# Two transformer layers: linear attention, feed-forward, causal softmax attention, spectral mixing

A Trainium2 kernel in raw Bass, and a series of changes to it. Each change is traced through the code, then its result is given.

The activations stay in `x_all` in SBUF, and each engine runs its own queue, ordered against the others only by semaphores. `phases` streams 16 groups through four software-pipelined phases (feed-forward, linear attention, feed-forward, spectral). `batches` then runs causal softmax attention over 32 batches of eight head pairs: two batches are written out, a loop covers 2 to 29, and two close it. The work passes through fixed PSUM banks: `BANK_QK` for queries and keys, banks 1 to 4 for scores, `BANK_T` and `BANK_Y` for transposed probabilities and outputs, and `BANK_X` for projections and spectral work. Several matmul operands are split into high and low parts, and every bank handover is a count on a semaphore such as `pTb_ready` or `v_ready`.

## The inputs

The reference program's inputs, by name, type and shape:

~~~text
L0_attn_x: float32 [32, 256, 128]
L0_attn_Wq: float32 [128, 128]
L0_attn_bq: float32 [128]
L0_attn_Wd: float32 [128, 32]
L0_attn_bd: float32 [32]
L0_attn_Wu: float32 [32, 256]
L0_attn_bu: float32 [256]
L0_attn_Wo: float32 [128, 128]
L0_attn_bo: float32 [128]
L0_ffn_weight: float32 [128, 128]
L0_ffn_aux_weight1: float32 [128, 128]
L0_ffn_aux_weight2: float32 [128, 128]
L0_ffn_bias: float32 [128]
L1_attn_Q: float32 [64, 128, 16]
L1_attn_K: float32 [64, 128, 16]
L1_attn_V: float32 [64, 128, 16]
L1_attn_W: float32 [128, 64, 16]
L1_ffn_w_freq_real: float32 [128, 128]
L1_ffn_w_freq_imag: float32 [128, 128]
L1_ffn_bias: float32 [128]
~~~

## The kernel

This version passes the check below. Parts that the changes do not touch are left out, as marked.

~~~python
import concourse.bass as bass
import numpy as np
from concourse import mybir
from contextlib import ExitStack
F32 = mybir.dt.float32
F32R = mybir.dt.float32r
BF16 = mybir.dt.bfloat16
ALU = mybir.AluOpType
ACT = mybir.ActivationFunctionType
AX = mybir.AxisListType
B, T, D = 32, 256, 128
P = 128
TILES = B * T // P
BT = T // P
G = 16
GT = TILES // G
GB = B // G
GW = GT * D
H0, R = 16, 32
E0 = D // H0
H, DQ, DV = 16, 64, 64
PAIRS = H // 2
EPS = 1e-5
Z_EPS = 1e-6
MASKED = -3.0e38
SCORE_SCALE = 1.0 / D
OUT_SCALE = 1.0 / H
LEAD = 5
class Count:
    def __init__(self, i, step=1, base=0):
        self.i, self.step, self.base = i, step, base
    def __add__(self, n):
        return Count(self.i, self.step, self.base + n)
    __radd__ = __add__
    def __sub__(self, n):
        return self + -n
    def __mul__(self, n):
        return Count(self.i, self.step * n, self.base * n)
    __rmul__ = __mul__
def count(n):
    return n.i * n.step + n.base if isinstance(n, Count) else n
def phases(eng, plan, early={}):
    def turn(stages, t):
        for lead, f in stages:
            if 0 <= t + lead < G:
                f(t + lead, (t + lead) % 2)
    last = (G - LEAD) // 2
    before = []
    for stages in plan:
        for t in range(-LEAD, 2):
            if t < 0:
                turn(before, G + t)
            if t in early and not before:
                early[t]()
            turn(stages, t)
        with eng.Fori(1, last) as i:
            for j in range(2):
                for lead, f in stages:
                    f(Count(i, 2, j + lead), (j + lead) % 2)
        for t in range(2 * last, G - LEAD):
            turn(stages, t)
        before = stages
    for t in range(G - LEAD, G):
        turn(before, t)
def batches(eng, batch, loop):
    batch(0, 0, first=True)
    batch(1, 1)
    with loop(1, B // 2 - 1) as i:
        for j in range(2):
            batch(Count(i, 2, j), j)
    batch(B - 2, 0)
    batch(B - 1, 1, last=True)
def has_batch(b):
    return isinstance(b, Count) or b < B
def above_0(n):
    return isinstance(n, Count) or n > 0
def build(nc, x, Wq, bq, Wd, bd, Wu, bu, Wo, bo, W1, W2, W3, ffn_bias, Q, K, V, W, w_re, w_im, fft_bias, dft, out):
    ctx = ExitStack()
    with ctx:
        def sb(name, shape, dt=F32):
            return ctx.enter_context(nc.sbuf_tensor(name, shape, dt))
        def sem(name):
            return ctx.enter_context(nc.semaphore(name))
# ... lines 84 to 93 left out
        BQ, FFN_B, FFT_B, BO_B, KV_B = 0, D, 2 * D, 3 * D, 4 * D
# ... lines 95 to 133 left out
        ps = ctx.enter_context(nc.psum_tensor("ps", [P, 8, 512], F32))
# ... lines 135 to 143 left out
        mm_done = sem("mm_done"); th_ready = sem("th_ready"); x_ready = sem("x_ready")
        q_done = sem("q_done"); kv_done = sem("kv_done"); ek_ready = sem("ek_ready"); eq_ready = sem("eq_ready"); v0_ready = sem("v0_ready"); phi_ready = sem("phi_ready")
        ctx_done = sem("ctx_done"); cbd_ready = sem("cbd_ready"); nd_done = sem("nd_done")
        den_ready = sem("den_ready"); zr_ready = sem("zr_ready"); y0_ready = sem("y0_ready"); y0t_done = sem("y0t_done"); yT0_ready = sem("yT0_ready")
        qk_done = sem("qk_done"); qkhi_ready = sem("qkhi_ready"); qklo_ready = sem("qklo_ready")
        s_done = sem("s_done"); max_ready = sem("max_ready"); exp_ready = sem("exp_ready")
        rinv_ready = sem("rinv_ready"); pn_ready = sem("pn_ready"); pt_done = sem("pt_done")
        pTa_ready = sem("pTa_ready"); pTb_ready = sem("pTb_ready")
        pv_done = sem("pv_done"); y_ready = sem("y_ready")
        v_done = sem("v_done"); v_ready = sem("v_ready"); w_done = sem("w_done")
        xhi_ready = sem("xhi_ready"); xlo_ready = sem("xlo_ready")
        z_stats_done = sem("z_stats_done"); z_mv_ready = sem("z_mv_ready"); z_veps_ready = sem("z_veps_ready")
        z_rstd_ready = sem("z_rstd_ready"); z_xn_ready = sem("z_xn_ready"); z_tr_done = sem("z_tr_done")
        z_xT_ready = sem("z_xT_ready"); out_ready = sem("out_ready"); out_done = sem("out_done")
        block = ctx.enter_context(nc.Block())
        FFN_LOADS, SMALL_LOADS, BIAS_LOADS = 3, 8, 5
        X_LOADS = (0, 2, 5, G)
        def xg(g, t=0, n=GT):
            return x_all[:, bass.ds(count(g * GW + t * D), n * D)]
        def xb(b, t=0, n=BT):
            return x_all[:, bass.ds(count(b * (BT * D) + t * D), n * D)]
        LIN_Q, LIN_KV, LIN_C, LIN_N, LIN_O = 1, 2, 4, 5, 7
        kv = ps[:, LIN_KV:LIN_KV + 2, :].rearrange("p b (t n) -> p (b t) n", n=2 * P)
        num_den = ps[:, LIN_N:LIN_N + 2, :].rearrange("p b (t n) -> p (b t) n", n=2 * P)
        BANK_OUT = 5
        V_BANKS, W_BANKS = (4, 7), (0, 6)
        BANK_QK, BANK_S, BANK_X, BANK_T, BANK_Y = 0, 1, 5, 6, 7
        FIRST_V_BANKS = (BANK_X, BANK_T)
        FFN1, LIN, FFN2, SPEC1 = range(4)
        SOFT = 4 * G
        ACT_TILES = {FFN1: 2, LIN: 2, FFN2: 2, SPEC1: 2}
        X_TURN, LN_TURN, W_TURN, V_TURN, Z_TURN = 2, 4, 3, 6, 6
        def pr_of(p):
            return 0 if p % 2 == 0 else 1 + p % PAIRS // 2 % 2
        W_STEPS = ((0, 6), (6, 12), (12, 16))
        QK_SCALES = (SCORE_SCALE, 1.0)
        @block.sync
        def _(sp):
            def tiles_of(a, b0, b1):
                return a[b0:b1].rearrange("b (t p) d -> p (b t) d", p=P)
            for k, w in enumerate((W1, W2, W3)):
                sp.dma_start(w123_s[:, k, :], w).then_inc(in_ffn, 16)
            for loaded, g0, g1 in zip(in_x, X_LOADS, X_LOADS[1:]):
                if g0 == X_LOADS[2]:
                    for dst, src in ((bd_s[:], bd.unsqueeze(1)), (wd_s[:], Wd), (wu_s[:], Wu), (wq_s[:], Wq), (wo_s[:], Wo),
                                     (wre_s[:], w_re), (wim_s[:], w_im), (dft_s[:].rearrange("p a d -> p (a d)"), dft)):
                        sp.dma_start(dst, src).then_inc(in_small, 16)
                sp.dma_start(x_all[:, g0 * GW:g1 * GW].rearrange("p (t d) -> p t d", d=D), tiles_of(x, g0 * GB, g1 * GB)).then_inc(loaded, 16)
            sp.dma_start(q_raw, Q.rearrange("q d h -> q (d h)")).then_inc(in_qk, 16)
            sp.dma_start(k_raw, K.rearrange("q d h -> q (d h)")).then_inc(in_qk, 16)
            sp.dma_start(v_raw, V.rearrange("q d h -> q (d h)")).then_inc(in_vw, 16)
            sp.dma_start(w_raw, W.rearrange("d v h -> d (v h)")).then_inc(in_vw, 16)
            with sp.Fori(0, G) as i:
                g = Count(i)
                sp.wait_ge(out_ready, count(GB * g + GB))
                sp.dma_start(out[bass.ds(count(g * GB), GB)].rearrange("b (t p) d -> p (b t) d", p=P),
                             xg(g).rearrange("p (t d) -> p t d", d=D)).then_inc(out_done, 16)
            sp.wait_ge(out_done, 16 * G)
        @block.gpsimd
        def _(pool):
# ... lines 204 to 210 left out
            nc.gpsimd.memset(vones[:], 1.0)
            pool.wait_ge(pool_step, 3)
            nc.gpsimd.affine_select(out=ident[:], in_=ident[:], compare_op=ALU.not_equal, fill=1.0, base=0,
                                    pattern=[[-1, P]], channel_multiplier=1).then_inc(pool_const, 1)
# ... lines 215 to 217 left out
            nc.gpsimd.affine_select(out=hm, in_=hm, compare_op=ALU.is_ge, fill=0.0, base=0,
                                    pattern=[[0, GB], [-E0, H0], [0, E0]], channel_multiplier=1).then_inc(pool_step, 1)
            pool.wait_ge(pool_step, 4)
            nc.gpsimd.affine_select(out=hm, in_=hm, compare_op=ALU.is_ge, fill=0.0, base=E0 - 1,
                                    pattern=[[0, GB], [E0, H0], [0, E0]], channel_multiplier=-1).then_inc(pool_const, 1)
            POOL0 = 4
            def inv_std(n, j, w):
                pool.wait_ge(mv_ready, count(n + 1))
                if above_0(n - 1):
                    pool.wait_ge(xn_ready, count(n - 1))
                if w == GT and above_0(n - 1):
                    pool.wait_ge(xn_act_ready, count(n - 1))
                if w == GT:
                    nc.gpsimd.tensor_tensor(neg_mean[:, j, :], mv[:, j, :, 0], minus_1[:], ALU.mult).then_inc(neg_mean_ready, 1)
                nc.gpsimd.tensor_tensor(veps[:, j, 0:w], mv[:, j, 0:w, 1], eps_t[:, 0:w], ALU.add).then_inc(pool_step, 1)
                pool.wait_ge(pool_step, count(n + (POOL0 + 1)))
                nc.gpsimd.tensor_tensor(rstd[:, j, 0:w], veps[:, j, 0:w], half_neg[:, 0:w], ALU.pow).then_inc(rstd_ready, 1)
                if w == GT:
                    pool.wait_ge(rstd_ready, count(n + 1))
                    pool.wait_ge(neg_mean_ready, count(n + 1))
                    nc.gpsimd.tensor_tensor(shift[:, j, :], neg_mean[:, j, :], rstd[:, j, :], ALU.mult).then_inc(shift_ready, 1)
            def g_inv_std(phase):
                return lambda g, j: inv_std(g + phase * G, j, GT)
            phases(pool, [[(5, g_inv_std(phase))] for phase in (FFN1, LIN, FFN2, SPEC1)])
            def scale_probs(n, j, buf):
                pool.wait_ge(rinv_ready, count(n + 1))
                r = rinv[:, j, :].rearrange("p (h q) -> p h q", h=2)
                nc.gpsimd.tensor_tensor(pr[:, buf, :, 0, :], pr[:, buf, :, 0, :],
                                        r[:, :, 0:1].to_broadcast([P, 2, P]), ALU.mult)
                nc.gpsimd.tensor_tensor(pr[:, buf, :, 1:3, :].rearrange("p h b k -> p h (b k)"),
                                        pr[:, buf, :, 1:3, :].rearrange("p h b k -> p h (b k)"),
                                        r[:, :, 1:2].to_broadcast([P, 2, 2 * P]), ALU.mult).then_inc(pn_ready, 1)
            pool.wait_ge(in_vw, 32)
            nc.gpsimd.tensor_copy(w_heads.rearrange("d (h v) -> d h v", h=H),
                                  w_raw.rearrange("d (v h) -> d h v", h=H)).then_inc(w_heads_ready, 1)
            def z_inv_std(b):
                pool.wait_ge(z_mv_ready, count(b + 1))
                if above_0(b):
                    pool.wait_ge(z_xn_ready, count(b))
                nc.gpsimd.tensor_tensor(z_veps[:], z_mv[:, :, 1], eps_t[:, 0:BT], ALU.add).then_inc(z_veps_ready, 1)
                pool.wait_ge(z_veps_ready, count(b + 1))
                nc.gpsimd.tensor_tensor(z_rstd[:], z_veps[:], half_neg[:, 0:BT], ALU.pow).then_inc(z_rstd_ready, 1)
            inv_std(SOFT, 0, BT)
            inv_std(SOFT + 1, 1, BT)
            def batch(b, jb, first=False, last=False):
                for p in range(PAIRS):
                    scale_probs(b * PAIRS + p, p % 2, pr_of(p))
                    if p == LN_TURN and has_batch(b + 2):
                        inv_std(b + (SOFT + 2), jb, BT)
                    if p == Z_TURN and not first:
                        z_inv_std(b - 1)
            batches(pool, batch, pool.Fori)
            z_inv_std(B - 1)
        @block.vector
        def _(dve):
            nc.vector.memset(bias_bf[:], 0.0)
            nc.vector.memset(kvrow[:], 0.0)
            steps = [0]
            def rowstep(ins):
                steps[0] += 1
                ins.then_inc(su_row, 1)
                dve.wait_ge(su_row, count(steps[0]))
            def split(cur, at, n):
                for part in range(3):
                    piece = bias_bf[32 * part:32 * part + 1, at:at + n]
                    rowstep(nc.vector.tensor_copy(piece, cur))
                    if part < 2:
                        nxt = rest[:, part, 0:n]
                        rowstep(nc.vector.tensor_copy(nxt, piece))
                        rowstep(nc.vector.tensor_tensor(nxt, cur, nxt, ALU.subtract))
                        cur = nxt
            def bias_parts():
                dve.wait_ge(in_bias, 16 * BIAS_LOADS)
                nc.vector.tensor_scalar(rows[:, BQ:BQ + D], rows[:, BQ:BQ + D], 1.0, None, ALU.add)
                rowstep(nc.vector.tensor_scalar(rows[:, FFT_B:FFT_B + D], rows[:, FFT_B:FFT_B + D], 0.5, None, ALU.mult))
# ... lines 293 to 324 left out
                def f(g, j):
                    if phase == FFN1 and isinstance(g, int) and g in X_LOADS:
                        dve.wait_ge(in_x[X_LOADS.index(g)], 16)
                    stats(g + phase * G, lambda t: xg(g, t, 1), GT, j, 0 if phase == FFN1 else g + ((phase - 1) * G + 1))
                return f
            def g_norm(phase):
                return lambda g, j: normalise(g + phase * G, lambda t: xg(g, t, 1), GT - ACT_TILES[phase], j)
            def add_tanh(k):
                def f(g, j):
                    dve.wait_ge(th_ready, count(g + (k * G + 1)))
                    nc.vector.scalar_tensor_tensor(out=xg(g), in0=th[:, j, :], scalar=0.5, in1=xg(g),
                                                   op0=ALU.mult, op1=ALU.add).then_inc(x_ready, 1)
                return f
            def add_bank(done, base, bank):
                def f(g, j):
                    dve.wait_ge(done, count(g + (base + 1)))
                    nc.vector.tensor_tensor(xg(g), ps[:, bank(j), :], xg(g), ALU.add).then_inc(x_ready, 1)
                return f
# ... lines 343 to 373 left out
            phases(dve, [[(3, g_norm(FFN1)), (5, g_stats(FFN1)), (0, add_tanh(0))],
# ... lines 375 to 378 left out
                   early={-2: bias_parts, 1: bias_of_keys_values})
            def ln_soft_stats(b, j):
                stats(b + SOFT, lambda t: xb(b, t, 1), BT, j, 4 * G)
            def ln_soft_norm(b, j):
                normalise(b + SOFT, lambda t: xb(b, t, 1), BT, j)
            def x_low(b, j):
                dve.wait_ge(xhi_ready, count(b + 1))
                nc.vector.tensor_tensor(x_lo[:, j, :], ps[:, BANK_X, 0:T], x_hi[:, j, :].bitcast(F32), ALU.subtract).then_inc(xlo_ready, 1)
            def qk_low(n, j):
                dve.wait_ge(qkhi_ready, count(n + 1))
                if above_0(2 * n - 2):
                    dve.wait_ge(s_done, count(2 * n - 2))
                nc.vector.tensor_tensor(qk_lo[:, j].rearrange("p s k -> p (s k)"), ps[:, BANK_QK, :],
                                        qk_hi[:, j].rearrange("p s k -> p (s k)").bitcast(F32), ALU.subtract).then_inc(qklo_ready, 1)
            def mask_scores(n, j):
                if above_0(2 * n - 2):
                    dve.wait_ge(exp_ready, count(2 * n - 2))
                for h in range(2):
                    dve.wait_ge(s_done, count(2 * n + (1 + h)))
                    nc.vector.memset(pause[:, 2 * j + h:2 * j + h + 1], 0.0)
                    for qt in range(2):
                        w = (qt + 1) * P
                        o = ps[:, BANK_S + 2 * j + h, qt * P:qt * P + w]
                        last = nc.vector.tensor_tensor_reduce(o, o, mask[:, T - w:T], -1.0, -MASKED, ALU.add, ALU.min,
                                                              neg_max[:, j, 2 * h + qt:2 * h + qt + 1])
                    last.then_inc(max_ready, 1)
            def inv_sum(n, j):
                dve.wait_ge(exp_ready, count(2 * n + 2))
                if above_0(n - 1):
                    dve.wait_ge(pn_ready, count(n - 1))
                nc.vector.reciprocal(rinv[:, j, :], rsum[:, j, :]).then_inc(rinv_ready, 1)
            def probs_T(n, j):
                dve.wait_ge(pt_done, count(n + 1))
                if above_0(n - 1):
                    dve.wait_ge(pv_done, count(n - 1))
                nc.vector.tensor_copy(pT[:, j].rearrange("p h b q -> p (h b q)")[:, 0:512],
                                      ps[:, BANK_T, :]).then_inc(pTa_ready, 1)
            def add_z(b, w_after=None):
                dve.wait_ge(w_done, count(b + 1 if w_after is None else w_after))
                nc.vector.tensor_tensor(xb(b), ps[:, BANK_X, 0:BT * D], xb(b), ALU.add).then_inc(x_ready, 1)
            def add_spectral(b, w_after):
                dve.wait_ge(w_done, count(w_after))
                nc.vector.tensor_tensor(xb(b), ps[:, BANK_X, BT * D:], xb(b), ALU.add).then_inc(out_ready, 1)
            def z_stats(b):
                dve.wait_ge(x_ready, count(b + (SOFT + 1)))
                nc.vector.memset(pause[:, 6:7], 0.0)
                for t in range(BT):
                    last = nc.vector.bn_stats(z_bst[:, t, :], xb(b, t, 1))
                last.then_inc(z_stats_done, 1)
                dve.wait_ge(z_stats_done, count(b + 1))
                nc.vector.memset(pause[:, 5:6], 0.0)
                for t in range(BT):
                    last = nc.vector.bn_aggr(z_mv[:, t, :], z_bst[:, t, :])
                last.then_inc(z_mv_ready, 1)
            def z_norm(b):
                dve.wait_ge(z_rstd_ready, count(b + 1))
                if above_0(b):
                    dve.wait_ge(z_tr_done, count(b))
                for t in range(BT):
                    last = nc.vector.tensor_scalar(z_xn[:, t * D:(t + 1) * D], xb(b, t, 1), z_mv[:, t, 0:1],
                                                   z_rstd[:, t:t + 1], ALU.subtract, ALU.mult)
                last.then_inc(z_xn_ready, 1)
# ... lines 441 to 447 left out
            def v_low():
                for i in range(2):
                    dve.wait_ge(su_hi, count(4 + i + 1))
                    nc.vector.tensor_tensor(v_lo[:, 512 * i:512 * i + 512], ps[:, V_BANKS[i], :],
                                            v_hi[:, 512 * i:512 * i + 512].bitcast(F32), ALU.subtract).then_inc(su_lo, 1)
            ln_soft_stats(0, 0)
            ln_soft_norm(0, 0)
            ln_soft_stats(1, 1)
            qk_weights_low()
            x_low(0, 0)
            v_low()
            ln_soft_norm(1, 1)
            qk_low(0, 0)
            qk_low(1, 1)
            mask_scores(0, 0)
            mask_scores(1, 1)
            def batch(b, jb, first=False, last=False):
                for p in range(PAIRS):
                    n, j = b * PAIRS + p, p % 2
                    if p == LN_TURN + 3 and has_batch(b + 2):
                        ln_soft_norm(b + 2, jb)
                    inv_sum(n, j)
                    if p == LN_TURN and has_batch(b + 2):
                        ln_soft_stats(b + 2, jb)
                    if p == Z_TURN and not first:
                        z_stats(b - 1)
                    if not (last and p >= PAIRS - 2):
                        qk_low(n + 2, j)
                    if p == 0 and above_0(b - 1):
                        z_norm(b - 2)
                    if p == X_TURN and not last:
                        x_low(b + 1, 1 - jb)
                    if p == W_TURN + 2 and not first:
                        add_z(b - 1)
                        if above_0(b - 1):
                            add_spectral(b - 2, b)
                    if not (first and p == 0):
                        probs_T(n - 1, 1 - j)
                    if p % 2 == 1 and not (last and p == PAIRS - 1):
                        mask_scores(n + 1, 0)
                        mask_scores(n + 2, 1)
            batches(dve, batch, lambda start, end: nc.Fori(start, end, engines=[dve.engine], head_slot={dve.engine: 0}))
            z_norm(B - 2)
            probs_T(B * PAIRS - 1, 1)
            add_spectral(B - 2, B)
            add_z(B - 1, B + 1)
            z_stats(B - 1)
            z_norm(B - 1)
            add_spectral(B - 1, B + 2)
        @block.scalar
        def _(act):
            for done, dst, src in ((in_bias, rows[:, FFN_B:FFN_B + D], ffn_bias.unsqueeze(0)), (in_bias, rows[:, BQ:BQ + D], bq.unsqueeze(0)),
                                   (in_bias, rows[:, FFT_B:FFT_B + D], fft_bias.unsqueeze(0)),
                                   (in_bias, rows[:, BO_B:BO_B + D], bo.unsqueeze(0)), (in_bias, rows[:, KV_B:KV_B + 2 * D], bu.unsqueeze(0))):
                act.dma_start(dst, src).then_inc(done, 16)
            act.wait_ge(su_pe, 1)
            nc.scalar.copy(wt_s[:, 0:2, :].rearrange("p a d -> p (a d)"), ps[:, 0, 0:2 * D]).then_inc(su_ev, 1)
# ... lines 505 to 516 left out
            def qk_weights_high():
                for i in range(4):
                    act.wait_ge(su_pe, count(6 + i))
                    nc.scalar.mul(wqk_hi[:, i // 2, 512 * (i % 2):512 * (i % 2) + 512], ps[:, i, :], QK_SCALES[i // 2]).then_inc(su_hi, 1)
            def v_high():
                for i in range(2):
                    act.wait_ge(su_pe, count(10 + i))
                    nc.scalar.copy(v_hi[:, 512 * i:512 * i + 512], ps[:, V_BANKS[i], :]).then_inc(su_hi, 1)
            def w_out():
                for i in range(2):
                    act.wait_ge(su_pe, count(12 + i))
                    nc.scalar.mul(wz[:, 4 * i:4 * i + 4, :].rearrange("p h d -> p (h d)"), ps[:, W_BANKS[i], :], OUT_SCALE).then_inc(su_ev, 1)
# ... lines 529 to 540 left out
            def xT_out(phase):
                def f(g, j):
# ... lines 543 to 546 left out
                    else:
                        if above_0(g + (phase * G - 1)):
                            act.wait_ge(mm_done, count(g + (phase * G - 1)))
                    nc.scalar.copy(xT[:, j, :], ps[:, 0 if phase == LIN else j, :]).then_inc(xT_ready, 1)
                return f
            def tanh(phase, k):
# ... lines 553 to 558 left out
            def exp_k(g, j):
                act.wait_ge(kv_done, count(g + 1))
                if above_0(2 * g - 1):
                    act.wait_ge(phi_ready, count(2 * g - 1))
                nc.scalar.activation(ek[:], kv[:, :, 0:P], ACT.Exp, bias=-1.0).then_inc(ek_ready, 1)
            def values_lin(g, j):
                if above_0(g):
                    act.wait_ge(ctx_done, count(g))
                nc.scalar.copy(vones[:, :, 0:P], kv[:, :, P:2 * P]).then_inc(v0_ready, 1)
# ... lines 568 to 572 left out
            def y0T_out(g, j):
                act.wait_ge(y0t_done, count(g + 1))
                act.wait_ge(mm_done, count(g + G))
                nc.scalar.copy(yT0[:], ps[:, LIN_C, :]).then_inc(yT0_ready, 1)
            phases(act, [[(2, xT_out(FFN1)), (3, act_norm(FFN1)), (1, tanh(FFN1, 0))],
# ... lines 578 to 580 left out
                   early={0: small_out})
            def x_high(b, j):
                act.wait_ge(tr_done, count(b + (SOFT + 1)))
                if above_0(2 * PAIRS * (b - 1)):
                    act.wait_ge(s_done, count(2 * PAIRS * (b - 1)))
                nc.scalar.copy(x_hi[:, j, :], ps[:, BANK_X, 0:T]).then_inc(xhi_ready, 1)
            def qk_high(n, j):
                act.wait_ge(qk_done, count(n + 1))
                if above_0(2 * n - 2):
                    act.wait_ge(s_done, count(2 * n - 2))
                nc.scalar.copy(qk_hi[:, j].rearrange("p s k -> p (s k)"), ps[:, BANK_QK, :]).then_inc(qkhi_ready, 1)
            def exp_head(n, j, h, buf):
                act.wait_ge(max_ready, count(2 * n + (1 + h)))
                if h == 0:
                    kept = n - 1 if buf == 0 else n - 3
                    if above_0(kept):
                        act.wait_ge(pt_done, count(kept))
                    if above_0(n - 1):
                        act.wait_ge(rinv_ready, count(n - 1))
                for qt in range(2):
                    w = (qt + 1) * P
                    at = 2 * h + qt
                    dst = pr[:, buf, h, 0, :] if qt == 0 else pr[:, buf, h, 1:3, :].rearrange("p b k -> p (b k)")
                    last = nc.scalar.activation(dst, ps[:, BANK_S + 2 * j + h, qt * P:qt * P + w], ACT.Exp,
                                                bias=neg_max[:, j, at:at + 1], scale=-1.0, accum_out=rsum[:, j, at:at + 1])
                last.then_inc(exp_ready, 1)
            def probs_T(n, j):
                act.wait_ge(pt_done, count(n + 1))
                if above_0(n - 1):
                    act.wait_ge(pv_done, count(n - 1))
                nc.scalar.copy(pT[:, j].rearrange("p h b q -> p (h b q)")[:, 512:768], ps[:, BANK_Y, j * T:(j + 1) * T]).then_inc(pTb_ready, 1)
            def values_out(b, j, c, bank=BANK_X):
                act.wait_ge(v_done, count(4 * b + (c + 1)))
                if c == 0:
                    if above_0(PAIRS * (b - 1)):
                        act.wait_ge(pv_done, count(PAIRS * (b - 1)))
                nc.scalar.copy(vv[:, j, c % 2, 512 * (c // 2):512 * (c // 2) + 512], ps[:, bank, :]).then_inc(v_ready, 1)
            def y_out(b, jb, p, first=False):
                act.wait_ge(pv_done, count(b * PAIRS + p))
                if p == 1 and above_0(b - 1):
                    act.wait_ge(w_done, count(b - 1))
                at = jb * PAIRS + p - 1
                if at > 0:
                    nc.scalar.copy(y_ring[:, (at - 1) * T:(at + 1) * T], ps[:, BANK_Y, :]).then_inc(y_ready, 1)
                else:
                    if not first:
                        nc.scalar.copy(yT[:, 1, PAIRS - 1, :], ps[:, BANK_Y, 0:T])
                    nc.scalar.copy(yT[:, 0, 0, :], ps[:, BANK_Y, T:2 * T]).then_inc(y_ready, 1)
            def last_y_out():
                act.wait_ge(pv_done, B * PAIRS)
                nc.scalar.copy(yT[:, 1, PAIRS - 1, :], ps[:, BANK_Y, 0:T]).then_inc(y_ready, 1)
            def z_xT_out(b, w_after=None):
                act.wait_ge(z_tr_done, count(b + 1))
                if above_0(b):
                    act.wait_ge(w_done, count(b + 1 if w_after is None else w_after))
                nc.scalar.copy(z_xT[:], ps[:, BANK_X, T:2 * T]).then_inc(z_xT_ready, 1)
            qk_weights_high()
            x_high(0, 0)
            v_high()
            w_out()
            qk_high(0, 0)
            for c in range(2):
                values_out(0, 0, c, FIRST_V_BANKS[c])
            qk_high(1, 1)
            exp_head(0, 0, 0, 0)
            exp_head(0, 0, 1, 0)
            def batch(b, jb, first=False, last=False):
                for p in range(PAIRS):
                    n, j = b * PAIRS + p, p % 2
                    if p % 2 == 0 and p > 0:
                        y_out(b, jb, p - 1, first)
                    if p == 0 and not first:
                        y_out(b - 1, 1 - jb, PAIRS - 1)
                    if not (last and p >= PAIRS - 2):
                        qk_high(n + 2, j)
                    if p == X_TURN and above_0(b - 1):
                        z_xT_out(b - 2)
                    if p == X_TURN and not last:
                        x_high(b + 1, 1 - jb)
                    if p % 2 == 0:
                        exp_head(n + 1, 1, 0, pr_of(p + 1))
                    if p < 2:
                        values_out(b, jb, p + 2)
                    if p >= V_TURN and not last:
                        values_out(b + 1, 1 - jb, p - V_TURN)
                    if not (first and p == 0):
                        probs_T(n - 1, 1 - j)
                    if p % 2 == 0:
                        exp_head(n + 1, 1, 1, pr_of(p + 1))
                    elif not (last and p == PAIRS - 1):
                        exp_head(n + 1, 0, 0, 0)
                        exp_head(n + 1, 0, 1, 0)
            batches(act, batch, act.Fori)
            y_out(B - 1, 1, PAIRS - 1)
            z_xT_out(B - 2)
            probs_T(B * PAIRS - 1, 1)
            last_y_out()
            z_xT_out(B - 1, B + 1)
        @block.tensor
        def _(pe):
            mm, tr = nc.tensor.matmul, nc.tensor.transpose
            wu_kv = wu_s[:].rearrange("r (h s e) -> r s h e", s=2, e=E0)
            pe.wait_ge(pool_const, 3)
            pe.wait_ge(in_ffn, 16 * FFN_LOADS)
            tr(ps[:, 0, 0:D], w123_s[:, 0, :], ident[:])
            tr(ps[:, 0, D:2 * D], w123_s[:, 1, :], ident[:]).then_inc(su_pe, 1)
            pe.wait_ge(su_ev, 1)
            mm(ps[:, 2, 0:D], wt_s[:, 1, :], w123_s[:, 2, :], start=True, stop=True).then_inc(su_pe, 1)
            pe.wait_ge(su_ev, 2)
            mm(ps[:, 3, 0:D], wt_s[:, 0, :], w23[:], start=True, stop=True).then_inc(su_pe, 1)
            pe.wait_ge(su_ev, 3)
            def small_products():
                pe.wait_ge(in_small, 16 * SMALL_LOADS)
                tr(ps[0:R, 2, 0:D], wd_s[:], ident[:])
                cos, sin, nsin = (dft_s[:, k, :] for k in range(3))
# ... lines 696 to 743 left out
            def bias_rows(at, n):
                return bias_bf[:, at:at + n].unsqueeze(1).to_broadcast([P, 512 // n, n])
# ... lines 746 to 828 left out
            def qk_product(n, p, jb, j):
                of_pair = slice(p * 2 * DQ, (p + 1) * 2 * DQ)
                for s in range(2):
                    o = ps[:, BANK_QK, s * T:(s + 1) * T]
                    mm(o, wqk_hi[:, s, of_pair], x_hi[:, jb, :], start=True, stop=False, skip_group_check=True)
                    mm(o, wqk_hi[:, s, of_pair], x_lo[:, jb, :], start=False, stop=False, skip_group_check=True)
                    last = mm(o, wqk_lo[:, s, of_pair], x_hi[:, jb, :], start=False, stop=True, skip_group_check=True)
                last.then_inc(qk_done, 1)
            def scores(n, jb, j):
                pe.wait_ge(qklo_ready, count(n + 1))
                if above_0(2 * n - 2):
                    pe.wait_ge(exp_ready, count(2 * n - 2))
                for qt in range(2):
                    w = (qt + 1) * P
                    for k, (q, key) in enumerate(((qk_hi, qk_hi), (qk_hi, qk_lo), (qk_lo, qk_hi))):
                        for h in range(2):
                            of_head = slice(h * DQ, (h + 1) * DQ)
                            last = mm(ps[:, BANK_S + 2 * j + h, qt * P:qt * P + w], q[of_head, j, 0, qt * P:(qt + 1) * P],
                                      key[of_head, j, 1, 0:w], start=(k == 0), stop=(k == 2), skip_group_check=True)
                            if qt == 1 and k == 2:
                                last.then_inc(s_done, 1)
            def probs_transpose(n, j, buf, y_calls):
                pe.wait_ge(pn_ready, count(n + 1))
                if above_0(n):
                    pe.wait_ge(pTa_ready, count(n))
                for k in range(6):
                    if k == 4 and above_0(n):
                        pe.wait_ge(pTb_ready, count(n))
                        pe.wait_ge(y_ready, count(y_calls))
                    to = ps[:, BANK_T, k * P:(k + 1) * P] if k < 4 else ps[:, BANK_Y, j * T + (k - 4) * P:j * T + (k - 3) * P]
                    last = tr(to, pr[:, buf, k // 3, k % 3, :], ident[:])
                last.then_inc(pt_done, 1)
            def values(b, j, c, bank=BANK_X):
                at = slice(512 * (c // 2), 512 * (c // 2) + 512)
                tok = slice((c % 2) * P, (c % 2 + 1) * P)
                mm(ps[:, bank, :], x_hi[:, j, tok], v_hi[:, at], start=True, stop=False, skip_group_check=True)
                mm(ps[:, bank, :], x_hi[:, j, tok], v_lo[:, at], start=False, stop=False, skip_group_check=True)
                mm(ps[:, bank, :], x_lo[:, j, tok], v_hi[:, at], start=False, stop=True, skip_group_check=True).then_inc(v_done, 1)
            def products(n, p, jb, j, half):
                pe.wait_ge(pTa_ready, count(n + 1))
                pe.wait_ge(pTb_ready, count(n + 1))
                for kt in range(BT):
                    for k in range(2):
                        h = 2 * p + k
                        last = mm(ps[k * DV:(k + 1) * DV, BANK_Y, half * T + kt * P:(half + 1) * T], vv[:, jb, kt, h * DV:(h + 1) * DV],
                                  pT[:, j, k, 0:2, :] if kt == 0 else pT[:, j, k, 2, :], start=(kt == 0), stop=(kt == 1),
                                  skip_group_check=True)
                last.then_inc(pv_done, 1)
            def project_out(b, j, steps, only=False):
                pe.wait_ge(y_ready, count(PAIRS // 2 * (b + 1) + 1))
                for k in range(*steps):
                    t, p = k // PAIRS, k % PAIRS
                    last = mm(ps[:, BANK_X, t * D:(t + 1) * D], yT[:, j, p, t * P:(t + 1) * P], wz[:, p, :],
                              start=(p == 0), stop=(p == PAIRS - 1), skip_group_check=True)
                if (only or not above_0(b)) and steps[1] == BT * PAIRS:
                    last.then_inc(w_done, 1)
            def spectral_transpose(b):
                pe.wait_ge(z_xn_ready, count(b + 1))
                for t in range(BT):
                    last = tr(ps[:, BANK_X, T + t * P:T + (t + 1) * P], z_xn[:, t * D:(t + 1) * D], ident[:])
                last.then_inc(z_tr_done, 1)
            def spectral_product(b):
                o = ps[:, BANK_X, BT * D:]
                mm(o.rearrange("p (t d) -> p t d", d=D), ones_bf[:, 0:P],
                   bias_bf[:, FFT_B:FFT_B + D].unsqueeze(1).to_broadcast([P, BT, D]), start=True, stop=False, skip_group_check=True)
# ... lines 894 to 898 left out
            pe.wait_ge(x_ready, 4 * G)
            x_transpose(0, 0)
            v_weights()
            out_weights()
            pe.wait_ge(su_lo, 4)
            pe.wait_ge(xlo_ready, 1)
            pe.wait_ge(su_ev, 6)
            qk_product(0, 0, 0, 0)
            pe.wait_ge(su_lo, 6)
            values(0, 0, 0)
            pe.wait_ge(su_ev, 7)
            values(0, 0, 1, FIRST_V_BANKS[1])
            pe.wait_ge(qklo_ready, 1)
            qk_product(1, 1, 0, 1)
            scores(0, 0, 0)
            scores(1, 0, 1)
            def batch(b, jb, first=False, last=False):
                for p in range(PAIRS):
                    n, j = b * PAIRS + p, p % 2
                    if not (last and p >= PAIRS - 2):
                        pe.wait_ge(qklo_ready, count(n + 2))
                        qk_product(n + 2, (p + 2) % PAIRS, jb if p + 2 < PAIRS else 1 - jb, j)
                    if p < 2:
                        pe.wait_ge(v_ready, count(4 * b + (p + 2)))
                        values(b, jb, p + 2)
                    if p == X_TURN:
                        pe.wait_ge(v_ready, count(4 * (b + 1)))
                        if not last:
                            x_transpose(b + 1, 1 - jb)
                        if above_0(b - 1):
                            spectral_transpose(b - 2)
                    if p == W_TURN and not first:
                        if not last:
                            pe.wait_ge(xlo_ready, count(b + 2))
                        if above_0(b - 1):
                            pe.wait_ge(z_xT_ready, count(b - 1))
                    if W_TURN <= p < W_TURN + len(W_STEPS) and not first:
                        project_out(b - 1, 1 - jb, W_STEPS[p - W_TURN])
                    if p == W_TURN + len(W_STEPS) - 1 and above_0(b - 1):
                        spectral_product(b - 2)
                    if p == V_TURN and not last:
                        pe.wait_ge(xlo_ready, count(b + 2))
                        if not first:
                            pe.wait_ge(x_ready, count(b + SOFT))
                        if above_0(b - 1):
                            pe.wait_ge(out_ready, count(b - 1))
                    if p > V_TURN and not last:
                        pe.wait_ge(v_ready, count(4 * (b + 1) + (p - V_TURN)))
                    if p >= V_TURN and not last:
                        values(b + 1, 1 - jb, p - V_TURN)
                    if not (first and p == 0):
                        probs_transpose(n - 1, 1 - j, pr_of(p - 1), b * (PAIRS // 2) + p // 2)
                    if p % 2 == 1:
                        if not (last and p == PAIRS - 1):
                            scores(n + 1, jb if p + 1 < PAIRS else 1 - jb, 0)
                            scores(n + 2, jb if p + 2 < PAIRS else 1 - jb, 1)
                        pe.wait_ge(pTb_ready, count(n))
                        if p > 1:
                            products(n - 2, p - 2, jb, 1, 0)
                        elif not first:
                            products(n - 2, PAIRS - 1, 1 - jb, 1, 0)
                        products(n - 1, p - 1, jb, 0, 1)
            batches(pe, batch, pe.Fori)
            pe.wait_ge(out_ready, B - 2)
            spectral_transpose(B - 2)
            probs_transpose(B * PAIRS - 1, 1, pr_of(PAIRS - 1), B * PAIRS // 2)
            pe.wait_ge(z_xT_ready, B - 1)
            spectral_product(B - 2)
            products(B * PAIRS - 1, PAIRS - 1, 1, 1, 0)
            pe.wait_ge(out_ready, B - 1)
            project_out(B - 1, 1, (0, BT * PAIRS), only=True)
            spectral_transpose(B - 1)
            pe.wait_ge(z_xT_ready, B)
            spectral_product(B - 1)
_INS = ["L0_attn_x", "L0_attn_Wq", "L0_attn_bq", "L0_attn_Wd", "L0_attn_bd", "L0_attn_Wu", "L0_attn_bu",
        "L0_attn_Wo", "L0_attn_bo", "L0_ffn_weight", "L0_ffn_aux_weight1", "L0_ffn_aux_weight2", "L0_ffn_bias",
        "L1_attn_Q", "L1_attn_K", "L1_attn_V", "L1_attn_W", "L1_ffn_w_freq_real", "L1_ffn_w_freq_imag", "L1_ffn_bias"]
def dft_tables():
    a = 2 * np.pi / D * (np.arange(D)[:, None] * np.arange(D)[None, :] % D)
    return np.concatenate([np.cos(a), np.sin(a), -np.sin(a)], axis=1).astype(np.float32)
def kernel(**inputs):
    import concourse.bacc as bacc
    from concourse.bass_utils import run_bass_kernel_spmd
    nc = bacc.Bacc("TRN2", target_bir_lowering=False, num_devices=1)
    arrays, args = {}, []
    for name in _INS:
        a = np.ascontiguousarray(inputs[name])
        arrays[name] = a
        args.append(nc.dram_tensor(name, a.shape, mybir.dt.from_np(a.dtype), kind="ExternalInput").ap())
    arrays["dft"] = dft_tables()
    args.append(nc.dram_tensor("dft", (D, 3 * D), F32, kind="ExternalInput").ap())
    args.append(nc.dram_tensor("out", (B, T, D), F32, kind="ExternalOutput").ap())
# ... lines 991 to 994 left out
~~~

## The check

Each version is built for the chip and then run in the instruction-level simulator with its race detector on. The run must end, and the outputs must be finite and agree with the reference within bounds. A version can fail by a data race (a PSUM bank conflict among them), a semaphore race, a deadlock, NaN or inf, wrong values, a read of memory that it has not written, or a refusal by the build. The simulator fills memory that was never written with NaN and refuses most reads of bytes that still belong to an earlier tile.

## Change 1, to the kernel above

This one passes the check and is taken as given; some later changes start from it.

~~~diff
--- before.py
+++ after.py
@@ -62,10 +62,10 @@
         before = stages
     for t in range(G - LEAD, G):
         turn(before, t)
-def batches(eng, batch, loop):
+def batches(eng, batch):
     batch(0, 0, first=True)
     batch(1, 1)
-    with loop(1, B // 2 - 1) as i:
+    with eng.Fori(1, B // 2 - 1) as i:
         for j in range(2):
             batch(Count(i, 2, j), j)
     batch(B - 2, 0)
@@ -168,7 +168,7 @@
         BANK_OUT = 5
         V_BANKS, W_BANKS = (4, 7), (0, 6)
         BANK_QK, BANK_S, BANK_X, BANK_T, BANK_Y = 0, 1, 5, 6, 7
-        FIRST_V_BANKS = (BANK_X, BANK_T)
+        FIRST_V_BANKS = (BANK_X, BANK_T, BANK_Y, BANK_X)
         FFN1, LIN, FFN2, SPEC1 = range(4)
         SOFT = 4 * G
         ACT_TILES = {FFN1: 2, LIN: 2, FFN2: 2, SPEC1: 2}
@@ -266,12 +266,14 @@
                         inv_std(b + (SOFT + 2), jb, BT)
                     if p == Z_TURN and not first:
                         z_inv_std(b - 1)
-            batches(pool, batch, pool.Fori)
+            batches(pool, batch)
             z_inv_std(B - 1)
         @block.vector
         def _(dve):
             nc.vector.memset(bias_bf[:], 0.0)
             nc.vector.memset(kvrow[:], 0.0)
+            for k in range(6):
+                nc.vector.memset(pause[:, k:k + 1], 0.0)
             steps = [0]
             def rowstep(ins):
                 steps[0] += 1
@@ -486,7 +488,7 @@
                     if p % 2 == 1 and not (last and p == PAIRS - 1):
                         mask_scores(n + 1, 0)
                         mask_scores(n + 2, 1)
-            batches(dve, batch, lambda start, end: nc.Fori(start, end, engines=[dve.engine], head_slot={dve.engine: 0}))
+            batches(dve, batch)
             z_norm(B - 2)
             probs_T(B * PAIRS - 1, 1)
             add_spectral(B - 2, B)
@@ -670,7 +672,7 @@
                     elif not (last and p == PAIRS - 1):
                         exp_head(n + 1, 0, 0, 0)
                         exp_head(n + 1, 0, 1, 0)
-            batches(act, batch, act.Fori)
+            batches(act, batch)
             y_out(B - 1, 1, PAIRS - 1)
             z_xT_out(B - 2)
             probs_T(B * PAIRS - 1, 1)
@@ -958,7 +960,7 @@
                         elif not first:
                             products(n - 2, PAIRS - 1, 1 - jb, 1, 0)
                         products(n - 1, p - 1, jb, 0, 1)
-            batches(pe, batch, pe.Fori)
+            batches(pe, batch)
             pe.wait_ge(out_ready, B - 2)
             spectral_transpose(B - 2)
             probs_transpose(B * PAIRS - 1, 1, pr_of(PAIRS - 1), B * PAIRS // 2)
~~~

## Change 2, on top of change 1

~~~diff
--- before.py
+++ after.py
@@ -168,7 +168,7 @@
         BANK_OUT = 5
         V_BANKS, W_BANKS = (4, 7), (0, 6)
         BANK_QK, BANK_S, BANK_X, BANK_T, BANK_Y = 0, 1, 5, 6, 7
-        FIRST_V_BANKS = (BANK_X, BANK_T, BANK_Y, BANK_X)
+        FIRST_V_BANKS = (BANK_X, BANK_T)
         FFN1, LIN, FFN2, SPEC1 = range(4)
         SOFT = 4 * G
         ACT_TILES = {FFN1: 2, LIN: 2, FFN2: 2, SPEC1: 2}
@@ -655,10 +655,10 @@
                         y_out(b - 1, 1 - jb, PAIRS - 1)
                     if not (last and p >= PAIRS - 2):
                         qk_high(n + 2, j)
+                    if p == X_TURN and not last:
+                        x_high(b + 1, 1 - jb)
                     if p == X_TURN and above_0(b - 1):
                         z_xT_out(b - 2)
-                    if p == X_TURN and not last:
-                        x_high(b + 1, 1 - jb)
                     if p % 2 == 0:
                         exp_head(n + 1, 1, 0, pr_of(p + 1))
                     if p < 2:
~~~

The change shortens `FIRST_V_BANKS` to two entries and makes the scalar engine run `x_high` before `z_xT_out` at `X_TURN`. Two things are to be checked: whether the reads of `BANK_X` by `x_high` and `x_low` are safe against the writes of `spectral_transpose` to that bank, and whether `project_out` and `spectral_product` write `BANK_X` only after `x_low` and `z_xT_out` have read it.

At p = 2 the tensor engine issues `x_transpose(b + 1, 1 - jb)` and then `spectral_transpose(b - 2)`, which writes columns T to 2T of `BANK_X` and increments `z_tr_done`. `x_high(b + 1, 1 - jb)` reads columns 0 to T of that bank after waits on `tr_done` and `s_done`, and `spectral_transpose` increments neither. In the version it starts from, `z_xT_out` stood ahead on the scalar queue and waited for `z_tr_done`. Now, in batch 2, `x_high(3, 1)` can read bank 5 while `spectral_transpose(0)` still writes it. The Trainium skill's PSUM page says two engines on one bank and quadrant collide even at different columns.

A second fault follows: `x_low` on the vector engine waits only for `xhi_ready`, so it can read the bank beside `z_xT_out`. Both come after `x_high`, so the first fault is met first.

At `W_TURN` the tensor engine waits for `xlo_ready` at b + 2 and `z_xT_ready` at b - 1 before `project_out`, and `spectral_product` follows on the same queue. That place holds.

Verdict: it fails with a data race.

Result: the version failed with a data race.

~~~text
PsumBankConflict: PSUM bank conflict (core 0): Activation READ(ps) and the earlier PE WRITE(ps) both use PSUM bank 5, partitions 0-31, and nothing orders them: the earlier instruction is PE instruction #1565 and engine Activation is only synchronized with PE instructions through #1563. Two engines may not access one 2048-byte PSUM bank within the same 32-partition quadrant at the same time, reads included and whether or not their bytes overlap (here partitions 0-127 on PE and 0-127 on Activation): the bank is one single-ported RAM per partition and the hardware does not arbitrate. On trn2 the NEFF runs to completion and NRT reports TRAINIUM_NC_ERROR_TYPE_PSUM_COLLISION (NRT_EXEC_COMPLETED_WITH_ERR, code 1004), a colliding read can return corrupted data and a colliding Activation or DVE write is mostly dropped; measured for every pairing of a PE write, an Activation read or write and a DVE read or write in one block, clean across quadrants and across banks. Order the two with a semaphore wait, or put them on different banks. (neuron-cc's scheduler fences such pairs, in a pass concourse does not run; Tile serializes the accesses to each PSUM bank.)
[cut]
~~~

## Change 3, on top of change 1

~~~diff
--- before.py
+++ after.py
@@ -172,7 +172,7 @@
         FFN1, LIN, FFN2, SPEC1 = range(4)
         SOFT = 4 * G
         ACT_TILES = {FFN1: 2, LIN: 2, FFN2: 2, SPEC1: 2}
-        X_TURN, LN_TURN, W_TURN, V_TURN, Z_TURN = 2, 4, 3, 6, 6
+        X_TURN, LN_TURN, W_TURN, V_TURN, Z_TURN = 1, 2, 2, 5, 6
         def pr_of(p):
             return 0 if p % 2 == 0 else 1 + p % PAIRS // 2 % 2
         W_STEPS = ((0, 6), (6, 12), (12, 16))
@@ -272,8 +272,6 @@
         def _(dve):
             nc.vector.memset(bias_bf[:], 0.0)
             nc.vector.memset(kvrow[:], 0.0)
-            for k in range(6):
-                nc.vector.memset(pause[:, k:k + 1], 0.0)
             steps = [0]
             def rowstep(ins):
                 steps[0] += 1
@@ -466,19 +464,22 @@
             def batch(b, jb, first=False, last=False):
                 for p in range(PAIRS):
                     n, j = b * PAIRS + p, p % 2
+                    if p % 2 == 0:
+                        inv_sum(n, j)
+                    if p == 0 and above_0(b - 1):
+                        z_norm(b - 2)
+                    if p == X_TURN + 1 and not last:
+                        x_low(b + 1, 1 - jb)
+                    if p == LN_TURN and has_batch(b + 2):
+                        ln_soft_stats(b + 2, jb)
                     if p == LN_TURN + 3 and has_batch(b + 2):
                         ln_soft_norm(b + 2, jb)
-                    inv_sum(n, j)
-                    if p == LN_TURN and has_batch(b + 2):
-                        ln_soft_stats(b + 2, jb)
                     if p == Z_TURN and not first:
                         z_stats(b - 1)
+                    if p % 2 == 1:
+                        inv_sum(n, j)
                     if not (last and p >= PAIRS - 2):
                         qk_low(n + 2, j)
-                    if p == 0 and above_0(b - 1):
-                        z_norm(b - 2)
-                    if p == X_TURN and not last:
-                        x_low(b + 1, 1 - jb)
                     if p == W_TURN + 2 and not first:
                         add_z(b - 1)
                         if above_0(b - 1):
@@ -644,36 +645,35 @@
             for c in range(2):
                 values_out(0, 0, c, FIRST_V_BANKS[c])
             qk_high(1, 1)
+            values_out(0, 0, 2, FIRST_V_BANKS[2])
             exp_head(0, 0, 0, 0)
             exp_head(0, 0, 1, 0)
+            values_out(0, 0, 3, FIRST_V_BANKS[3])
             def batch(b, jb, first=False, last=False):
                 for p in range(PAIRS):
                     n, j = b * PAIRS + p, p % 2
-                    if p % 2 == 0 and p > 0:
-                        y_out(b, jb, p - 1, first)
-                    if p == 0 and not first:
-                        y_out(b - 1, 1 - jb, PAIRS - 1)
+                    if p % 2 == 0:
+                        exp_head(n + 1, 1, 0, pr_of(p + 1))
                     if not (last and p >= PAIRS - 2):
                         qk_high(n + 2, j)
                     if p == X_TURN and above_0(b - 1):
                         z_xT_out(b - 2)
                     if p == X_TURN and not last:
                         x_high(b + 1, 1 - jb)
-                    if p % 2 == 0:
-                        exp_head(n + 1, 1, 0, pr_of(p + 1))
-                    if p < 2:
-                        values_out(b, jb, p + 2)
                     if p >= V_TURN and not last:
                         values_out(b + 1, 1 - jb, p - V_TURN)
+                    if p == 0 and not first:
+                        values_out(b, jb, 3)
                     if not (first and p == 0):
                         probs_T(n - 1, 1 - j)
                     if p % 2 == 0:
                         exp_head(n + 1, 1, 1, pr_of(p + 1))
-                    elif not (last and p == PAIRS - 1):
-                        exp_head(n + 1, 0, 0, 0)
-                        exp_head(n + 1, 0, 1, 0)
+                    else:
+                        if not (last and p == PAIRS - 1):
+                            exp_head(n + 1, 0, 0, 0)
+                            exp_head(n + 1, 0, 1, 0)
+                        y_out(b, jb, p, first)
             batches(act, batch)
-            y_out(B - 1, 1, PAIRS - 1)
             z_xT_out(B - 2)
             probs_T(B * PAIRS - 1, 1)
             last_y_out()
@@ -913,16 +913,19 @@
             pe.wait_ge(qklo_ready, 1)
             qk_product(1, 1, 0, 1)
             scores(0, 0, 0)
+            values(0, 0, 2, FIRST_V_BANKS[2])
             scores(1, 0, 1)
+            pe.wait_ge(v_ready, 1)
+            values(0, 0, 3)
             def batch(b, jb, first=False, last=False):
                 for p in range(PAIRS):
                     n, j = b * PAIRS + p, p % 2
                     if not (last and p >= PAIRS - 2):
                         pe.wait_ge(qklo_ready, count(n + 2))
                         qk_product(n + 2, (p + 2) % PAIRS, jb if p + 2 < PAIRS else 1 - jb, j)
-                    if p < 2:
-                        pe.wait_ge(v_ready, count(4 * b + (p + 2)))
-                        values(b, jb, p + 2)
+                    if p == 0 and not first:
+                        pe.wait_ge(v_ready, count(4 * b + 3))
+                        values(b, jb, 3)
                     if p == X_TURN:
                         pe.wait_ge(v_ready, count(4 * (b + 1)))
                         if not last:
~~~

The change moves several turns earlier, reorders the vector and scalar batches, shifts value products across the batch boundary and into the prologue, and drops the initial `pause` clears. Two things are to be checked: whether `values_out(0, 0, 2, ...)` has read `BANK_Y` before `probs_transpose` writes it, and whether every wait in the new order, including `y_out` on `pv_done`, is met without a cycle between engines.

`values(0, 0, 2, FIRST_V_BANKS[2])` writes bank 7 behind `pe.wait_ge(su_lo, 6)`, so `v_low` has left it. `values_out(0, 0, 2, ...)` reads it and brings `v_ready` to 3; `values_out(0, 0, 3, ...)`, next on the strict FIFO scalar queue among the value copies, brings it to 4. Batch 0 makes no `probs_transpose` or `products` in turn 0. In turn 1, `X_TURN` waits for `v_ready` at 4 before `probs_transpose`, so the read comes first.

`y_out` in odd turn p waits for `pv_done` at 8b + p, exactly the count after that turn's `products`. Those need `qklo_ready` at n + 3, `exp_ready` at 2n + 2 and `pTb_ready` at n. `qk_high(n + 2)`, the previous turn's exponentials and `probs_T(n - 1)` supply them, all ahead of `y_out`. `probs_transpose` there needs `y_ready` at 4b + p // 2, reached by turn p - 2.

`z_norm` in turn 0 feeds `spectral_transpose` in turn 1, `x_low` and `project_out` meet in turn 2, and `add_z` in turn 4 precedes `values` in turn 5. No circle forms.

Verdict: it passes the check.

Result: the version passed the check.

## Change 4, on top of change 3

~~~diff
--- before.py
+++ after.py
@@ -957,7 +957,6 @@
                         if not (last and p == PAIRS - 1):
                             scores(n + 1, jb if p + 1 < PAIRS else 1 - jb, 0)
                             scores(n + 2, jb if p + 2 < PAIRS else 1 - jb, 1)
-                        pe.wait_ge(pTb_ready, count(n))
                         if p > 1:
                             products(n - 2, p - 2, jb, 1, 0)
                         elif not first:
~~~

The change removes the tensor engine's wait on `pTb_ready` for count `n` ahead of the two `products` calls in odd turns. Two things are to be checked: whether the scalar `probs_T(n - 1)` has read its half of `BANK_Y` before `products(n - 2, ...)` writes that half, and whether each `products` call reads `pT` only after both copies into it are complete.

In an odd turn `probs_transpose(n - 1, ...)` has j = 0 and writes blocks 4 and 5 to columns 0 to T of `BANK_Y`. The scalar `probs_T(n - 1, 0)` copies them out and brings `pTb_ready` to n. `products(n - 2, ...)` has half 0, writes those same columns, and itself waits only for `pTa_ready` and `pTb_ready` at n - 1.

Take batch 0, turn 3, so n = 3. `products(1, ...)` needs `pTb_ready` at 2, reached by `probs_T(1)` a turn earlier. In between, `scores` for pairs 4 and 5 needs `qklo_ready` at 6 and `exp_ready` at 8; `qk_high(5)` and `exp_head(3, ...)` stand ahead of `probs_T(2)` on the scalar queue, so neither count covers it. The matmul can write bank 7, partitions 0 to 63, while the scalar engine reads it, and can destroy blocks not yet copied.

The reads of `pT` are safe: `products` waits for both semaphores at its own index plus one before its first matmul. The race is on the bank.

Verdict: it fails with a data race.

Result: the version failed with a data race.

~~~text
PsumBankConflict: PSUM bank conflict (core 0): PE WRITE(ps) and the earlier Activation READ(ps) both use PSUM bank 7, partitions 0-31, and nothing orders them: the earlier instruction is Activation instruction #405 and engine PE is only synchronized with Activation instructions through #404. Two engines may not access one 2048-byte PSUM bank within the same 32-partition quadrant at the same time, reads included and whether or not their bytes overlap (here partitions 0-127 on Activation and 0-63 on PE): the bank is one single-ported RAM per partition and the hardware does not arbitrate. On trn2 the NEFF runs to completion and NRT reports TRAINIUM_NC_ERROR_TYPE_PSUM_COLLISION (NRT_EXEC_COMPLETED_WITH_ERR, code 1004), a colliding read can return corrupted data and a colliding Activation or DVE write is mostly dropped; measured for every pairing of a PE write, an Activation read or write and a DVE read or write in one block, clean across quadrants and across banks. Order the two with a semaphore wait, or put them on different banks. (neuron-cc's scheduler fences such pairs, in a pass concourse does not run; Tile serializes the accesses to each PSUM bank.)
[cut]
~~~
